# Wider aggregation window, four-slot x staging in the node projection pass, and a new vector-engine order in the final layer norm

A Trainium2 kernel in raw Bass, reviewed for correctness before it was run.

## The reference

~~~python
import numpy as np
import jax
import jax.numpy as jnp
def _softmax(x, axis=-1):
    return jax.nn.softmax(x, axis=axis)
def _gelu(x):
    return jax.nn.gelu(x, approximate=True)
def _silu(x):
    return jax.nn.silu(x)
def _sigmoid(x):
    return jax.nn.sigmoid(x)
def _layernorm(x, axis=-1, eps=1e-05):
    m = jnp.mean(x, axis=axis, keepdims=True)
    v = jnp.var(x, axis=axis, keepdims=True)
    return (x - m) / jnp.sqrt(v + eps)
def _scatter_add(tgt, idx, src, axis=0):
    return tgt.at[idx].add(src)
def _segment_sum(src, seg, n):
    return jax.ops.segment_sum(src, seg, n)
kernel_name = 'mk_gnn_resnorm_d1_gnn_r8_727a1e'
def setup_inputs(seed: int=0):
    np.random.seed(seed)
    _w = jnp.asarray
    def _rec_inputs():
        import jax
        import jax.numpy as jnp
        _gk = jax.random.key(seed)
        x = -0.000202 + 1 * jax.random.normal(jax.random.fold_in(_gk, 1), (12500, 128), jnp.float32)
        _s = jax.random.randint(jax.random.fold_in(_gk, 2), (100000,), 0, 12500, jnp.int32)
        _d = jax.random.randint(jax.random.fold_in(_gk, 3), (100000,), 0, 12500, jnp.int32)
        _loop = jnp.arange(12500, dtype=jnp.int32)
        src = jnp.concatenate([_s, _d, _loop])
        dst = jnp.concatenate([_d, _s, _loop])
        _o = jnp.argsort(dst, stable=True)
        src = src[_o]
        dst = dst[_o]
        edge_attr_16 = 0.00028786 + 0.999816 * jax.random.normal(jax.random.fold_in(_gk, 11), (212500, 16), jnp.float32)
        return (x, src, dst, edge_attr_16)
    x, src, dst, edge_attr_16 = _rec_inputs()
    def _L0_gnn_setup():
        import jax, jax.numpy as jnp
        import numpy as np
        BN_EPS = 1e-05
        def _bn(x, gamma, beta):
            m = jnp.mean(x, axis=0)
            v = jnp.var(x, axis=0)
            return (x - m) * jax.lax.rsqrt(v + BN_EPS) * gamma + beta
        key = jax.random.key(seed)
        ks = jax.random.split(key, 12)
        N, E, D, ED = (6250, 75000, 128, 16)
        s = lambda k, sh: jax.random.normal(k, sh, dtype=jnp.float32) * 0.05
        return {'h': jax.random.normal(ks[0], (N, D), dtype=jnp.float32), 'edge_index': jax.random.randint(ks[1], (2, E), 0, N, dtype=jnp.int64), 'edge_attr': jax.random.normal(ks[2], (E, ED), dtype=jnp.float32), 'ee_w1': s(ks[3], (ED, D)), 'ee_b1': jnp.zeros((D,), jnp.float32), 'ee_g1': jnp.ones((D,), jnp.float32), 'ee_bb1': jnp.zeros((D,), jnp.float32), 'ee_w2': s(ks[4], (D, D)), 'ee_b2': jnp.zeros((D,), jnp.float32), 'mlp_w1': s(ks[5], (D, D)), 'mlp_b1': jnp.zeros((D,), jnp.float32), 'mlp_g1': jnp.ones((D,), jnp.float32), 'mlp_bb1': jnp.zeros((D,), jnp.float32), 'mlp_w2': s(ks[6], (D, D)), 'mlp_b2': jnp.zeros((D,), jnp.float32), 'mlp_g2': jnp.ones((D,), jnp.float32), 'mlp_bb2': jnp.zeros((D,), jnp.float32)}
    _L0_gnn_all = _L0_gnn_setup()
    _L0_gnn_in = {k: v for k, v in _L0_gnn_all.items() if k in ('ee_w1', 'ee_b1', 'ee_g1', 'ee_bb1', 'ee_w2', 'ee_b2', 'mlp_w1', 'mlp_b1', 'mlp_g1', 'mlp_bb1', 'mlp_w2', 'mlp_b2', 'mlp_g2', 'mlp_bb2')}
    del _L0_gnn_all
    return {'x': x, 'src': src, 'dst': dst, 'edge_attr_16': edge_attr_16, 'L0_gnn_ee_w1': _L0_gnn_in['ee_w1'], 'L0_gnn_ee_b1': _L0_gnn_in['ee_b1'], 'L0_gnn_ee_g1': _L0_gnn_in['ee_g1'], 'L0_gnn_ee_bb1': _L0_gnn_in['ee_bb1'], 'L0_gnn_ee_w2': _L0_gnn_in['ee_w2'], 'L0_gnn_ee_b2': _L0_gnn_in['ee_b2'], 'L0_gnn_mlp_w1': _L0_gnn_in['mlp_w1'], 'L0_gnn_mlp_b1': _L0_gnn_in['mlp_b1'], 'L0_gnn_mlp_g1': _L0_gnn_in['mlp_g1'], 'L0_gnn_mlp_bb1': _L0_gnn_in['mlp_bb1'], 'L0_gnn_mlp_w2': _L0_gnn_in['mlp_w2'], 'L0_gnn_mlp_b2': _L0_gnn_in['mlp_b2'], 'L0_gnn_mlp_g2': _L0_gnn_in['mlp_g2'], 'L0_gnn_mlp_bb2': _L0_gnn_in['mlp_bb2']}
def reference(x, src, dst, edge_attr_16, L0_gnn_ee_w1, L0_gnn_ee_b1, L0_gnn_ee_g1, L0_gnn_ee_bb1, L0_gnn_ee_w2, L0_gnn_ee_b2, L0_gnn_mlp_w1, L0_gnn_mlp_b1, L0_gnn_mlp_g1, L0_gnn_mlp_bb1, L0_gnn_mlp_w2, L0_gnn_mlp_b2, L0_gnn_mlp_g2, L0_gnn_mlp_bb2):
    import jax
    import jax.numpy as jnp
    def _L0_gnn_ref(h, edge_index, edge_attr, ee_w1, ee_b1, ee_g1, ee_bb1, ee_w2, ee_b2, mlp_w1, mlp_b1, mlp_g1, mlp_bb1, mlp_w2, mlp_b2, mlp_g2, mlp_bb2):
        import jax, jax.numpy as jnp
        import numpy as np
        BN_EPS = 1e-05
        def _bn(x, gamma, beta):
            m = jnp.mean(x, axis=0)
            v = jnp.var(x, axis=0)
            return (x - m) * jax.lax.rsqrt(v + BN_EPS) * gamma + beta
        N = h.shape[0]
        src, dst = (edge_index[0], edge_index[1])
        e = jax.nn.relu(_bn(edge_attr @ ee_w1 + ee_b1, ee_g1, ee_bb1)) @ ee_w2 + ee_b2
        agg_edge = jax.ops.segment_sum(e, dst, num_segments=N)
        h = h + agg_edge
        neigh = jax.ops.segment_sum(h[src], dst, num_segments=N)
        z = h + neigh
        z = jax.nn.relu(_bn(z @ mlp_w1 + mlp_b1, mlp_g1, mlp_bb1))
        z = jax.nn.relu(_bn(z @ mlp_w2 + mlp_b2, mlp_g2, mlp_bb2))
        return z
    edge_index = jnp.stack([src, dst])
    x = _layernorm(x + _L0_gnn_ref(x, edge_index, edge_attr_16, L0_gnn_ee_w1, L0_gnn_ee_b1, L0_gnn_ee_g1, L0_gnn_ee_bb1, L0_gnn_ee_w2, L0_gnn_ee_b2, L0_gnn_mlp_w1, L0_gnn_mlp_b1, L0_gnn_mlp_g1, L0_gnn_mlp_bb1, L0_gnn_mlp_w2, L0_gnn_mlp_b2, L0_gnn_mlp_g2, L0_gnn_mlp_bb2), axis=-1)
    return x
_drawn_inputs = setup_inputs
def setup_inputs(seed=0):
    import zlib
    import numpy as np
    out = dict(_drawn_inputs(seed))
    spreads = {'L0_gnn_ee_b1': (0.0, 0.1),
     'L0_gnn_ee_g1': (1.0, 0.2),
     'L0_gnn_ee_bb1': (0.0, 0.1),
     'L0_gnn_ee_b2': (0.0, 0.1),
     'L0_gnn_mlp_b1': (0.0, 0.1),
     'L0_gnn_mlp_g1': (1.0, 0.2),
     'L0_gnn_mlp_bb1': (0.0, 0.1),
     'L0_gnn_mlp_b2': (0.0, 0.1),
     'L0_gnn_mlp_g2': (1.0, 0.2),
     'L0_gnn_mlp_bb2': (0.0, 0.1)}
    factors = {}
    for name, (base, spread) in spreads.items():
        noise = np.random.default_rng([zlib.crc32(name.encode()), seed]).standard_normal(out[name].shape)
        drawn = base * np.exp(spread * noise) if base else spread * noise
        out[name] = jnp.asarray(drawn.astype(out[name].dtype))
    for name, factor in factors.items():
        out[name] = (out[name] * factor).astype(out[name].dtype)
    return out
~~~

## The kernel before

This version passed the check below.

Parts that the change does not touch are left out, as marked.

~~~python
from contextlib import ExitStack
import numpy as np
import concourse.bass as bass
from concourse import mybir
F32, F32R, I32, BF16 = mybir.dt.float32, mybir.dt.float32r, mybir.dt.int32, mybir.dt.bfloat16
ALU = mybir.AluOpType
ACT = mybir.ActivationFunctionType
AX_X = mybir.AxisListType.X
P = 128
N, E, D, ED = 12500, 212500, 128, 16
EPS = 1e-5
GROUP_TILES = 8
GROUP_EDGES = GROUP_TILES * P
GROUPS = -(-E // GROUP_EDGES)
TILES = GROUPS * GROUP_TILES
WINDOW = 80
ROUNDS_ALL = -(-N // WINDOW)
NT = ROUNDS_ALL * WINDOW + WINDOW
NO_NODE = 1 << 20
PAIR = 2
PARTS = 4
BODY = 4
BODIES = GROUPS // BODY
GROUP_COLS = GROUP_EDGES // PAIR
GRAM_COLS, GRAM_SLOTS = 1024, 4
GRAM_LOADS = TILES * ED // GRAM_COLS
GRAM_BODIES = GRAM_LOADS // GRAM_SLOTS
GRAM_REST = GRAM_LOADS % GRAM_SLOTS
CHUNK = 512
CHUNKS = N // CHUNK
TAIL = N - CHUNKS * CHUNK
PER = 4
BASE_ROWS = GROUPS // 2
assert GROUPS % BODY == 0 and TILES * ED % GRAM_COLS == 0 and CHUNKS % 12 == 0 and TAIL % PER == 0
def wait(engine, semaphore, value):
    if isinstance(value, int) and value <= 0:
        return
    engine.wait_ge(semaphore, value)
def build(nc, a):
    with ExitStack() as ctx:
        def sb(name, shape, dt=F32):
            return ctx.enter_context(nc.sbuf_tensor(name, shape, dt))
        def sem(name):
            return ctx.enter_context(nc.semaphore(name))
        table = sb("table", [P, 2, NT])
        rows = sb("rows", [P, 4, GROUP_TILES * D])
        onehot = sb("onehot", [P, 2, GROUP_TILES, WINDOW])
        ea = sb("ea", [P, 2, 2 * GROUP_COLS])
        ea_high = sb("ea_high", [P, 2, GROUP_COLS], F32R)
# ... lines 50 to 52 left out
        rel = sb("rel", [P, TILES])
        idx = sb("idx", [P, 2, 2 * GROUP_TILES], I32)
        iota = sb("iota_sb", [P, WINDOW])
        ident = sb("ident_sb", [P, P])
        block_mask = sb("block_mask_sb", [P, P])
        fold = sb("fold_sb", [P, ED])
        ones = sb("ones", [P, P])
        eps = sb("eps", [P, 1])
        ones_bf = sb("ones_bf", [P, P], BF16)
        ee_w1bd = sb("ee_w1bd_sb", [P, PAIR * D])
        ee_w1f = sb("ee_w1f", [P, PAIR * D])
        ee_w1high = sb("ee_w1high", [P, PAIR * D], F32R)
        ee_w1parts = sb("ee_w1parts", [P, PAIR * D], F32R)
        ee_shift = sb("ee_shift", [P, D])
        ee_negshift = sb("ee_negshift", [P, D])
        shift_col = sb("shift_col", [P, 1])
        per_edge = sb("per_edge", [P, 1])
        low_rows = sb("low_rows_sb", [P, 2])
        ee_w1 = sb("ee_w1_sb", [ED, D])
        ee_w2 = sb("ee_w2_sb", [D, D])
        mlp_w1 = sb("mlp_w1_sb", [D, D])
        mlp_w2 = sb("mlp_w2_sb", [D, D])
        rowvec = sb("rowvec", [P, 3, D])
        colvec = sb("colvec", [P, 7])
        stage_x = sb("stage_x", [P, 2, CHUNK])
        stage_h = sb("stage_h", [P, 2, CHUNK])
        stage_o = sb("stage_o", [P, 2, CHUNK])
        part = sb("part", [P, GRAM_LOADS, ED])
        part1 = sb("part1", [P, ED])
        gram = sb("gram", [P, P])
        gram1 = sb("gram1", [P, ED])
        mean_row = sb("mean_row", [1, ED])
        mean_col = sb("mean_col", [ED, 1])
        cov = sb("cov", [ED, ED])
        cov1 = sb("cov1", [ED, ED])
        prod = sb("prod", [ED, 2, D])
        bnrow = sb("bnrow", [P, 5, D])
        base_min = sb("base_min", [BASE_ROWS, 2])
        base0 = sb("base0", [P, GROUPS])
        base = sb("base", [P, GROUPS])
        base_i = sb("base_i", [1, GROUPS], I32)
        wide = sb("wide", [P, 4])
        rounds_i = sb("rounds_i", [1, 1], I32)
        bn_parts = sb("bn_parts", [P, CHUNKS + 1, 6])
        bn_out = sb("bn_out", [P, 2, 2])
        bn_col = sb("bn_col", [P, 2, 4])
        summed = sb("summed", [P, 2, CHUNK])
        ln_parts = sb("ln_parts", [P, 6, PER, 6])
        ln_out = sb("ln_out", [P, 6, PER, 2])
        ln_root = sb("ln_root", [P, 6, PER])
        ln_rstd = sb("ln_rstd", [P, 6, 2, PER])
        ps = ctx.enter_context(nc.psum_tensor("ps", [P, 8, 512], F32))
        base_dram = nc.dram_tensor("base_scratch", (GROUPS,), F32, kind="Internal").ap()
        h_dram = nc.dram_tensor("h_scratch", (N, D), F32, kind="Internal").ap()
        weights_in, dst_in, groups_in, base_out, base_in = (
            sem(n) for n in ("weights_in", "dst_in", "groups_in", "base_out", "base_in"))
        gram_in = [sem(f"gram_in{s}") for s in range(GRAM_SLOTS)]
        gram_summed, gram_done = sem("gram_summed"), sem("gram_done")
        base_ready, step, pe_step, cleared = sem("base_ready"), sem("step"), sem("pe_step"), sem("cleared")
        root_ready, checked = sem("root_ready"), sem("checked")
        WEIGHTS = 13 + 7
        def rewind(dve):
            dve.tensor_scalar(base[:], base0[:], wide[:, 2:3], None, ALU.mult)
        with nc.Block() as block:
            @block.sync
            def _(sp):
                def load(s, n):
                    sp.dma_start(rows[:, s, 0:GRAM_COLS],
                                 a["edges"][:, bass.ds(n * GRAM_COLS, GRAM_COLS)]).then_inc(gram_in[s], 16)
                def reload(s, i):
                    sp.wait_ge(gram_done, i * GRAM_SLOTS + (s + 1 - GRAM_SLOTS))
                    sp.wait_ge(gram_summed, i * GRAM_SLOTS + (s + 1 - GRAM_SLOTS))
                    load(s, i * GRAM_SLOTS + s)
                for s in range(GRAM_SLOTS):
                    load(s, s)
                sp.dma_start(table[0:BASE_ROWS, 1, 0:2 * GROUP_EDGES].bitcast(I32),
                             a["dst_groups"].rearrange("(r two) e -> r (two e)", two=2)).then_inc(groups_in, 16)
                sp.dma_start(dst_i[:], a["dst_tiles"]).then_inc(dst_in, 16)
# ... lines 131 to 136 left out
            def _(act):
                for t, n in ((ident, "ident"), (iota, "iota"), (block_mask, "block_mask"), (fold, "fold"),
                             (ee_w1bd, "ee_w1bd"), (low_rows, "low_rows"), (ee_w1, "ee_w1"), (ee_w2, "ee_w2"),
                             (mlp_w1, "mlp_w1"), (mlp_w2, "mlp_w2")):
                    act.dma_start(t[:], a[n]).then_inc(weights_in, 16)
# ... lines 142 to 155 left out
            def _(pool):
                pool.memset(eps[:], EPS).then_inc(cleared, 1)
                pool.memset(ones[:], 1.0).then_inc(cleared, 1)
                pool.memset(ones_bf[:], 1.0).then_inc(cleared, 1)
                pool.memset(table[:, 0, :], 0.0).then_inc(cleared, 1)
                pool.wait_ge(base_ready, 1)
                pool.memset(table[:, 1, :], 0.0).then_inc(cleared, 1)
                pool.wait_ge(base_in, 16)
                pool.wait_ge(base_ready, 2)
# ... lines 165 to 170 left out
                pool.wait_ge(checked, 2)
                pool.tensor_scalar(rel[:], rel[:], float(WINDOW), None, ALU.is_ge).then_inc(checked, 1)
                pool.wait_ge(checked, 3)
                pool.tensor_tensor(rel[:], rel[:], dst_i[:].bitcast(F32), ALU.mult).then_inc(checked, 1)
            @block.tensor
            def _(pe):
# ... lines 177 to 195 left out
                pe.matmul(ps[:, 2, 8:9], ones[:], wide[:, 0:1], start=True, stop=True)
                pe.matmul(ps[:, 3, 0:ED], gram[:], fold[:], start=True, stop=True).then_inc(pe_step, 1)
                pe.wait_ge(step, 5)
                pe.matmul(ps[0:ED, 4, 0:ED], fold[:], gram1[:], start=True, stop=True)
                pe.matmul(ps[0:ED, 5, 0:ED], mean_row[:], mean_row[:], start=True, stop=True).then_inc(pe_step, 1)
                pe.wait_ge(step, 7)
                pe.matmul(ps[0:ED, 6, 0:D], cov[:], ee_w1[:], start=True, stop=True).then_inc(pe_step, 1)
                pe.wait_ge(step, 9)
                pe.matmul(ps[:, 7, 0:D], ones[0:ED, :], prod[:, 0, :], start=True, stop=True)
                pe.matmul(ps[:, 7, D:2 * D], ones[0:ED, :], prod[:, 1, :], start=True, stop=True
                          ).then_inc(pe_step, 1)
                pe.wait_ge(step, 15)
                pe.matmul(ps[:, 0, 0:1], ee_shift[0:1, :], ones[0:1, 0:1], start=True, stop=True).then_inc(pe_step, 1)
                pe.wait_ge(step, 18)
                pe.matmul(ps[:, 1, 0:1], ee_w2[:], shift_col[:], start=True, stop=True).then_inc(pe_step, 1)
            @block.vector
            def _(dve):
# ... lines 213 to 222 left out
                def sum_slot(s, i):
                    dve.wait_ge(gram_in[s], 16 * (i + 1))
                    dve.tensor_reduce(part[:, bass.ds(i * GRAM_SLOTS + s, 1), :],
                                      rows[:, s, 0:GRAM_COLS].rearrange("p (n c) -> p c n", c=ED),
                                      AX_X, ALU.add).then_inc(gram_summed, 1)
                with dve.Fori(0, GRAM_BODIES) as i:
                    for s in range(GRAM_SLOTS):
# ... lines 230 to 290 left out
        def window_sums(dve, kinds):
            def make_onehot(g, u):
                wait(dve, sums_done, g - 1)
                dve.tensor_tensor(onehot[:, u % 2],
                                  iota[:].unsqueeze(1).broadcast_to([P, GROUP_TILES, WINDOW]),
                                  rel[:, bass.ds(g * GROUP_TILES, GROUP_TILES)].unsqueeze(2)
                                  .broadcast_to([P, GROUP_TILES, WINDOW]), ALU.is_equal).then_inc(onehot_done, 1)
            def clamp(g, u):
                dve.wait_ge(features_done, g + 1)
                wait(dve, sums_done, g - 1)
                b = 2 * (u % 2)
                dve.tensor_tensor(rows[:, u % 2, :].rearrange("p (t d) -> p t d", d=D),
# ... lines 303 to 305 left out
            def add_window(g, u):
                at = dve.value_load(base_i[0:1, bass.ds(g, 1)], min_val=0, max_val=NT - WINDOW)
                dve.wait_ge(sums_done, g + 1)
                wait(dve, added, g)
                here = table[:, 0:kinds, bass.ds(at, WINDOW)]
                dve.tensor_tensor(here, here, ps[:, 4 + 2 * (u % 2):4 + 2 * (u % 2) + kinds, 0:WINDOW], ALU.add
# ... lines 312 to 325 left out
            body(BODIES - 1, last=True)
            dve.tensor_scalar(base[:], base[:], float(WINDOW), None, ALU.add)
        nc.all_engine_barrier()
        rounds = nc.values_load(rounds_i[0:1, 0:1], min_val=1, max_val=ROUNDS_ALL)
        with nc.Fori(0, rounds):
            open_round()
            with nc.Block() as block:
                @block.sync
                def _(sp):
                    def load(i, s):
                        for part in range(PARTS):
                            sp.dma_start(ea[part * PAIR * ED:(part + 1) * PAIR * ED, s, :],
                                         a["edges_t"][:, bass.ds((i * 2 + s) * 2 * GROUP_COLS, 2 * GROUP_COLS)]
                                         ).then_inc(ea_in[s], 16)
                    load(0, 0)
                    load(0, 1)
                    with sp.Fori(1, BODIES) as i:
                        for s in range(2):
                            sp.wait_ge(parts_done, i * BODY + (2 * s - 2))
                            load(i, s)
                @block.scalar
                def _(act):
                    def high(i, u):
                        if u % 2 == 0:
                            act.wait_ge(ea_in[u // 2], 16 * PARTS * (i + 1))
                        wait(act, parts_done, i * BODY + (u - 1))
                        act.activation(ea_high[:, u % 2, :], ea[:, u // 2, (u % 2) * GROUP_COLS:(u % 2 + 1) * GROUP_COLS],
                                       ACT.Copy, scale=low_rows[:, 0:1]).then_inc(high_done, 1)
# ... lines 354 to 359 left out
                def _(pool):
                    def split(i, u):
                        wait(pool, features_done, i * BODY + (u - 1))
                        pool.wait_ge(high_done, i * BODY + u + 1)
                        pool.tensor_tensor(ea_parts[:, u % 2, :],
# ... lines 365 to 372 left out
                def _(pe):
                    def features(g, u):
                        wait(pe, clamped, g - 1)
                        pe.wait_ge(parts_done, g + 1)
                        for pair in range(GROUP_TILES // PAIR):
                            mm = pe.matmul(ps[:, 2 * (u % 2) + pair // 2, (pair % 2) * PAIR * D:(pair % 2 + 1) * PAIR * D],
                                           ea_parts[:, u % 2, pair * P:(pair + 1) * P], ee_w1parts[:],
                                           start=True, stop=True)
                        mm.then_inc(features_done, 1)
                    def sums(g, u):
                        wait(pe, added, g - 1)
                        pe.wait_ge(onehot_done, g + 1)
                        for t in range(GROUP_TILES):
                            pe.matmul(ps[:, 5 + 2 * (u % 2), 0:WINDOW], ones_bf[:],
                                      onehot[:, u % 2, t, :].bitcast(BF16)[:, 1:2 * WINDOW:2],
                                      start=(t == 0), stop=(t == GROUP_TILES - 1))
                        pe.wait_ge(clamped, g + 1)
                        for t in range(GROUP_TILES):
                            mm = pe.matmul(ps[:, 4 + 2 * (u % 2), 0:WINDOW], rows[:, u % 2, t * D:(t + 1) * D],
                                           onehot[:, u % 2, t, :], start=(t == 0), stop=(t == GROUP_TILES - 1))
                        mm.then_inc(sums_done, 1)
                    def body(i, last=False):
                        for u in range(BODY):
                            g = i * BODY + u
                            if not (last and u == BODY - 1):
                                features(g + 1, u + 1)
                            sums(g, u)
                    features(0, 0)
                    body(0)
                    with pe.Fori(1, BODIES - 1) as i:
                        body(i)
                    body(BODIES - 1, last=True)
                @block.vector
                def _(dve):
                    window_sums(dve, kinds=2)
        x_in, h_out = [sem("x_in0"), sem("x_in1")], [sem("h_out0"), sem("h_out1")]
        projected, h_half, h_ready, h_kept, turned, h_copied = (
            sem(n) for n in ("projected", "h_half", "h_ready", "h_kept", "turned", "h_copied"))
        def over_chunks(engine, step_of, slots=2):
            for s in range(slots):
                step_of(s, s, CHUNK)
            with engine.Fori(1, CHUNKS // slots) as i:
                for s in range(slots):
                    step_of(i * slots + s, s, CHUNK)
            step_of(CHUNKS, CHUNKS % slots, TAIL)
        def between(c, s, n):
            pass
        def lagging(engine, stages, slots):
            def step_of(c, s, n):
                for k, stage in enumerate(stages):
                    if isinstance(c, int) and c < k:
                        break
                    stage(c - k, (s - k) % slots, n if k == 0 else CHUNK)
            over_chunks(engine, step_of, slots=slots)
            for late in range(1, len(stages)):
                for k in range(late, len(stages)):
                    c = CHUNKS + late - k
                    stages[k](c, c % slots, TAIL if c == CHUNKS else CHUNK)
        def uses(c, s):
            return (c // 2) * 16 if isinstance(c, int) else (c - s) * 8
        def turn(pe, bank, source, n):
            for k in range(PER):
                tr = pe.transpose(ps[0:n // PER, bank, k * D:(k + 1) * D], source[:, k:n:PER], ident[:])
            return tr
        def rows_of(dram, c, n):
            return dram[bass.ds(c * CHUNK, n), :].rearrange("(p k) d -> p (k d)", k=PER)
        with nc.Block() as block:
            @block.sync
            def _(sp):
                def load(c, s, n):
                    wait(sp, h_ready, c - 1)
                    sp.dma_start(stage_x[:, s, 0:n], a["x_t"][:, bass.ds(c * CHUNK, n)]).then_inc(x_in[s], 16)
                def store(c, s, n):
                    sp.wait_ge(h_copied, c + 1)
                    sp.dma_start(rows_of(h_dram, c, n), stage_o[0:n // PER, s, :]).then_inc(h_out[s], 16)
                lagging(sp, [load, between, store], slots=2)
                sp.wait_ge(h_out[0], 16 * (CHUNKS // 2 + 1))
                sp.wait_ge(h_out[1], 16 * (CHUNKS // 2))
            @block.tensor
            def _(pe):
                def project(c, s, n):
                    wait(pe, h_half, c - 1)
                    pe.matmul(ps[:, s, 0:n], ee_w2[:], table[:, 0, bass.ds(c * CHUNK, n)], start=True, stop=True
                              ).then_inc(projected, 1)
                    if not (isinstance(c, int) and c == 0):
                        turn_h(c - 1, 1 - s, CHUNK)
                def turn_h(c, s, n):
                    pe.wait_ge(h_ready, c + 1)
                    wait(pe, h_copied, c - 1)
                    turn(pe, 2 + s, stage_h[:, s, :], n).then_inc(turned, 1)
                over_chunks(pe, project)
                turn_h(CHUNKS, 0, TAIL)
            @block.vector
            def _(dve):
                def combine(c, s, n):
                    dve.wait_ge(projected, c + 1)
                    wait(dve, turned, c - 1)
                    wait(dve, h_kept, c - 1)
                    dve.scalar_tensor_tensor(stage_h[:, s, 0:n], table[:, 1, bass.ds(c * CHUNK, n)], per_edge[:, 0:1],
                                             ps[:, s, 0:n], ALU.mult, ALU.add).then_inc(h_half, 1)
                    dve.wait_ge(x_in[s], uses(c, s) + 16)
                    dve.wait_ge(h_half, c + 1)
                    dve.tensor_tensor(stage_h[:, s, 0:n], stage_h[:, s, 0:n], stage_x[:, s, 0:n], ALU.add
                                      ).then_inc(h_ready, 1)
                over_chunks(dve, combine)
                rewind(dve)
            @block.scalar
            def _(act):
                def keep(c, s, n):
                    act.wait_ge(h_ready, c + 1)
                    act.copy(table[:, 0, bass.ds(c * CHUNK, n)], stage_h[:, s, 0:n]).then_inc(h_kept, 1)
                    act.wait_ge(turned, c + 1)
                    wait(act, h_out[s], uses(c, s))
                    act.copy(stage_o[0:n // PER, s, :], ps[0:n // PER, 2 + s, :]).then_inc(h_copied, 1)
                over_chunks(act, keep)
        with nc.Fori(0, rounds):
            open_round()
            with nc.Block() as block:
                @block.sync
                def _(sp):
                    def load(i, s):
                        sp.dma_start(idx[:, s, :], a["src_tiles"][:, bass.ds((i * 2 + s) * 2 * GROUP_TILES,
                                                                             2 * GROUP_TILES)]).then_inc(idx_in[s], 16)
                    load(0, 0)
                    load(0, 1)
                    with sp.Fori(1, BODIES) as i:
                        for s in range(2):
                            sp.wait_ge(gathered[2 * s], i * (16 * GROUP_TILES))
                            sp.wait_ge(gathered[2 * s + 1], i * (16 * GROUP_TILES))
                            load(i, s)
                @block.gpsimd
                def _(pool):
                    def body(i):
                        for u in range(BODY):
                            if u % 2 == 0:
                                pool.wait_ge(idx_in[u // 2], 16 * (i + 1))
                            wait(pool, sums_done, i * BODY + (u - 3))
                            pool.sem_inc(gathering, 1)
                            for t in range(GROUP_TILES):
                                k = (u % 2) * GROUP_TILES + t
                                pool.indirect_dma_start(
                                    rows[:, u, t * D:(t + 1) * D], None, h_dram,
                                    bass.IndirectOffsetOnAxis(ap=idx[:, u // 2, k:k + 1], axis=0)
                                ).then_inc(gathered[u], 16)
                    body(0)
# ... lines 518 to 520 left out
                def _(pe):
                    def body(i):
                        for u in range(BODY):
                            g = i * BODY + u
                            wait(pe, added, g - 1)
                            pe.wait_ge(onehot_done, g + 1)
                            pe.wait_ge(gathered[u], (i + 1) * (16 * GROUP_TILES))
                            for t in range(GROUP_TILES):
                                mm = pe.matmul(ps[:, 4 + 2 * (u % 2), 0:WINDOW], rows[:, u, t * D:(t + 1) * D],
                                               onehot[:, u % 2, t, :], start=(t == 0), stop=(t == GROUP_TILES - 1))
                            mm.then_inc(sums_done, 1)
# ... lines 532 to 535 left out
                def _(dve):
                    window_sums(dve, kinds=1)
        made, kept, stats, ready, bn_root = ([sem(f"{n}{k}") for k in range(2)]
                                    for n in ("made", "kept", "stats", "bn_ready", "bn_root"))
        relued = sem("relued")
        z, y1, y2 = table[:, 0], table[:, 1], table[:, 0]
        for layer in range(2):
            weight, bias = (mlp_w1, 1) if layer == 0 else (mlp_w2, 4)
            source, out = (z, y1) if layer == 0 else (y1, y2)
            with nc.Block() as block:
                @block.tensor
                def _(pe, layer=layer, weight=weight, source=source):
                    def dense(c, s, n):
                        wait(pe, kept[layer], c - 3)
                        if layer:
                            pe.wait_ge(relued, c + 1)
                        moving = stage_h[:, s % 2, 0:n] if layer else source[:, bass.ds(c * CHUNK, n)]
                        pe.matmul(ps[:, s, 0:n], weight[:], moving, start=True, stop=True).then_inc(made[layer], 1)
                    over_chunks(pe, dense, slots=4)
                @block.scalar
                def _(act, layer=layer, bias=bias, source=source, out=out):
                    def relu(c, s, n):
                        wait(act, made[1], c - 1)
                        act.activation(stage_h[:, s % 2, 0:n], source[:, bass.ds(c * CHUNK, n)], ACT.Relu,
                                       bias=bn_col[:, 0, 3:4], scale=bn_col[:, 0, 1:2]).then_inc(relued, 1)
                    def keep(c, s, n):
                        act.wait_ge(made[layer], c + 1)
                        act.activation(out[:, bass.ds(c * CHUNK, n)], ps[:, s, 0:n], ACT.Identity,
                                       bias=colvec[:, bias:bias + 1]).then_inc(kept[layer], 1)
                    def relu_and_keep(c, s, n):
                        relu(c, s, n)
                        if not (isinstance(c, int) and c == 0):
                            keep(c - 1, (s - 1) % 4, CHUNK)
                    if layer:
                        over_chunks(act, relu_and_keep, slots=4)
                        keep(CHUNKS, CHUNKS % 4, TAIL)
                    else:
                        over_chunks(act, keep, slots=4)
                    act.wait_ge(ready[layer], 1)
                    act.activation(bn_col[:, layer, 2:3], bn_out[:, layer, 1:2], ACT.Sqrt, bias=eps[:]
                                   ).then_inc(bn_root[layer], 1)
                @block.vector
                def _(dve, layer=layer, bias=bias, out=out):
                    def measure(c, s, n):
                        dve.wait_ge(kept[layer], c + 1)
                        dve.bn_stats(bn_parts[:, bass.ds(c, 1), :].rearrange("p o s -> p (o s)"),
                                     out[:, bass.ds(c * CHUNK, n)]).then_inc(stats[layer], 1)
                    over_chunks(dve, measure)
                    dve.wait_ge(stats[layer], CHUNKS + 1)
                    k = [0]
                    def link(ins):
                        k[0] += 1
                        ins.then_inc(ready[layer], 1)
                        dve.wait_ge(ready[layer], k[0])
                    link(dve.bn_aggr(bn_out[:, layer, :], bn_parts[:]))
                    dve.wait_ge(bn_root[layer], 1)
                    link(dve.reciprocal(bn_col[:, layer, 0:1], bn_col[:, layer, 2:3]))
                    link(dve.tensor_tensor(bn_col[:, layer, 1:2], bn_col[:, layer, 0:1],
                                           colvec[:, bias + 1:bias + 2], ALU.mult))
                    link(dve.tensor_tensor(bn_col[:, layer, 2:3], bn_out[:, layer, 0:1],
                                           bn_col[:, layer, 1:2], ALU.mult))
                    link(dve.tensor_tensor(bn_col[:, layer, 3:4], colvec[:, bias + 2:bias + 3],
                                           bn_col[:, layer, 2:3], ALU.subtract))
        xr_in, out_done = [sem("xr_in0"), sem("xr_in1")], [sem("out0"), sem("out1")]
        relu2, residual, turned2, ln_stat, measured, rooted, ln_ready, normed = (
            sem(n) for n in ("relu2", "residual", "turned2", "ln_stat", "measured", "rooted", "ln_ready", "normed"))
        ln_inverse = sem("ln_inverse")
        SLOTS = 6
        with nc.Block() as block:
            @block.sync
            def _(sp):
                def load(c, s, n):
                    wait(sp, residual, c - 1)
                    sp.dma_start(stage_x[:, s % 2, 0:n], a["x_t"][:, bass.ds(c * CHUNK, n)]).then_inc(xr_in[s % 2], 16)
                def store(c, s, n):
                    sp.wait_ge(normed, c + 1)
                    sp.dma_start(rows_of(a["out"], c, n), stage_o[0:n // PER, s % 2, :]).then_inc(out_done[s % 2], 16)
                lagging(sp, [load, between, between, between, between, store], SLOTS)
                sp.wait_ge(out_done[0], 16 * (CHUNKS // 2 + 1))
                sp.wait_ge(out_done[1], 16 * (CHUNKS // 2))
            @block.gpsimd
            def _(pool):
                def add_x(c, s, n):
                    pool.wait_ge(relu2, c + 1)
                    pool.wait_ge(xr_in[s % 2], uses(c, s % 2) + 16)
                    wait(pool, turned2, c - 1)
                    pool.tensor_tensor(summed[:, s % 2, 0:n], stage_h[:, s % 2, 0:n], stage_x[:, s % 2, 0:n], ALU.add
                                       ).then_inc(residual, 1)
                over_chunks(pool, add_x, slots=SLOTS)
            @block.tensor
            def _(pe):
                def to_rows(c, s, n):
                    pe.wait_ge(residual, c + 1)
                    wait(pe, normed, c - (SLOTS - 1))
                    turn(pe, s, summed[:, s % 2, :], n).then_inc(turned2, 1)
                over_chunks(pe, to_rows, slots=SLOTS)
            @block.vector
            def _(dve):
                def measure(c, s, n):
                    q = n // PER
                    dve.wait_ge(turned2, c + 1)
                    for k in range(PER):
                        ins = dve.bn_stats(ln_parts[0:q, s, k, :], ps[0:q, s, k * D:(k + 1) * D])
                    ins.then_inc(ln_stat, 1)
                def invert(c, s, n):
                    q = n // PER
                    dve.wait_ge(rooted, c + 1)
                    dve.reciprocal(ln_rstd[0:q, s, 0, :], ln_root[0:q, s, :]).then_inc(ln_inverse, 1)
                def aggregate(c, s, n):
                    q = n // PER
                    dve.wait_ge(ln_stat, c + 1)
                    if not isinstance(c, int) or c >= 3:
                        invert(c - 3, (s - 3) % SLOTS, CHUNK)
                    for k in range(PER):
                        ins = dve.bn_aggr(ln_out[0:q, s, k, :], ln_parts[0:q, s, k, :])
                    ins.then_inc(measured, 1)
                def shift(c, s, n):
                    q = n // PER
                    dve.wait_ge(ln_inverse, c + 1)
                    dve.scalar_tensor_tensor(ln_rstd[0:q, s, 1, :], ln_out[0:q, s, :, 0], -1.0, ln_rstd[0:q, s, 0, :],
                                             ALU.mult, ALU.mult).then_inc(ln_ready, 1)
                def step_of(c, s, n):
                    measure(c, s, n)
                    aggregate(c, s, n)
                    if not isinstance(c, int) or c >= 3:
                        shift(c - 3, (s - 3) % SLOTS, CHUNK)
                over_chunks(dve, step_of, slots=SLOTS)
                for c in (CHUNKS - 2, CHUNKS - 1, CHUNKS):
                    n = TAIL if c == CHUNKS else CHUNK
                    invert(c, c % SLOTS, n)
                    shift(c, c % SLOTS, n)
            @block.scalar
            def _(act):
                def relu(c, s, n):
                    wait(act, residual, c - 1)
                    act.activation(stage_h[:, s % 2, 0:n], y2[:, bass.ds(c * CHUNK, n)], ACT.Relu,
                                   bias=bn_col[:, 1, 3:4], scale=bn_col[:, 1, 1:2]).then_inc(relu2, 1)
                def root(c, s, n):
                    q = n // PER
                    act.wait_ge(measured, c + 1)
                    act.activation(ln_root[0:q, s, :], ln_out[0:q, s, :, 1], ACT.Sqrt, bias=eps[0:q, :]
                                   ).then_inc(rooted, 1)
                def normalize(c, s, n):
                    q = n // PER
                    act.wait_ge(ln_ready, c + 1)
                    wait(act, out_done[s % 2], uses(c, s % 2))
                    for k in range(PER):
                        ins = act.activation(stage_o[0:q, s % 2, k * D:(k + 1) * D], ps[0:q, s, k * D:(k + 1) * D],
                                             ACT.Identity, bias=ln_rstd[0:q, s, 1, k:k + 1],
                                             scale=ln_rstd[0:q, s, 0, k:k + 1])
                    ins.then_inc(normed, 1)
                lagging(act, [relu, between, root, between, normalize], SLOTS)
def kernel(x, src, dst, edge_attr_16, L0_gnn_ee_w1, L0_gnn_ee_b1, L0_gnn_ee_g1, L0_gnn_ee_bb1, L0_gnn_ee_w2,
           L0_gnn_ee_b2, L0_gnn_mlp_w1, L0_gnn_mlp_b1, L0_gnn_mlp_g1, L0_gnn_mlp_bb1, L0_gnn_mlp_w2,
# ... lines 690 to 692 left out
    def laid(v):
        return np.ascontiguousarray(v)
    padded = TILES * P
    x, src, dst, edges = (np.asarray(v) for v in (x, src, dst, edge_attr_16))
# ... lines 697 to 710 left out
    arrays = {
# ... lines 712 to 715 left out
        "edges_t": laid(edges_p.reshape(TILES // PAIR, PAIR, P, ED).transpose(1, 3, 0, 2)
                        .reshape(PAIR * ED, TILES // PAIR * P)),
        "ee_w1bd": laid(w1bd.reshape(P, PAIR * D)), "low_rows": laid(low.reshape(P, 2)), "ee_w1": laid(w1), "ee_w2": laid(L0_gnn_ee_w2),
        "mlp_w1": laid(L0_gnn_mlp_w1), "mlp_w2": laid(L0_gnn_mlp_w2),
        "ee_b1": laid(L0_gnn_ee_b1), "ee_g1": laid(L0_gnn_ee_g1), "ee_bb1": laid(L0_gnn_ee_bb1),
# ... lines 721 to 723 left out
        "ident": eye, "iota": laid(np.tile(np.arange(WINDOW, dtype=np.float32), (P, 1))),
        "block_mask": laid(np.kron(np.eye(P // ED, dtype=np.float32), np.ones((ED, ED), np.float32))),
        "fold": laid(np.tile(np.eye(ED, dtype=np.float32), (P // ED, 1))),
    }
    nc = bacc.Bacc("TRN2", target_bir_lowering=False, num_devices=1)
    aps = {n: nc.dram_tensor(f"in_{n}", v.shape, mybir.dt.from_np(v.dtype), kind="ExternalInput").ap()
           for n, v in arrays.items()}
    aps["out"] = nc.dram_tensor("out_0", (N, D), F32, kind="ExternalOutput").ap()
    build(nc, aps)
    r = run_bass_kernel_spmd(nc, [{f"in_{n}": v for n, v in arrays.items()}], core_ids=[0])
    return r.results[0]["out_0"]
~~~

## The change

The change widens the one-hot aggregation window from 80 to 96 nodes, so that each group of 1024 sorted edges fits one window with more slack. The pass that forms `h` prefetches `x_t` through four staging slots with one semaphore each, while the projection banks, `stage_h` and `stage_o` stay double buffered. In the final layer norm the vector engine finishes the reciprocal and shift of chunk `c - 3` before it measures chunk `c`, so the scalar engine can normalize earlier. A `sem_inc` between the statistics wait and the `bn_aggr` run takes the place of the reciprocal that stood there.

~~~diff
--- before.py
+++ after.py
@@ -12,9 +12,9 @@
 GROUP_TILES = 8
 GROUP_EDGES = GROUP_TILES * P
 GROUPS = -(-E // GROUP_EDGES)
 TILES = GROUPS * GROUP_TILES
-WINDOW = 80
+WINDOW = 96
 ROUNDS_ALL = -(-N // WINDOW)
 NT = ROUNDS_ALL * WINDOW + WINDOW
 NO_NODE = 1 << 20
 PAIR = 2
@@ -73,9 +73,9 @@
         mlp_w1 = sb("mlp_w1_sb", [D, D])
         mlp_w2 = sb("mlp_w2_sb", [D, D])
         rowvec = sb("rowvec", [P, 3, D])
         colvec = sb("colvec", [P, 7])
-        stage_x = sb("stage_x", [P, 2, CHUNK])
+        stage_x = sb("stage_x", [P, 4, CHUNK])
         stage_h = sb("stage_h", [P, 2, CHUNK])
         stage_o = sb("stage_o", [P, 2, CHUNK])
         part = sb("part", [P, GRAM_LOADS, ED])
         part1 = sb("part1", [P, ED])
@@ -404,9 +404,9 @@
                     body(BODIES - 1, last=True)
                 @block.vector
                 def _(dve):
                     window_sums(dve, kinds=2)
-        x_in, h_out = [sem("x_in0"), sem("x_in1")], [sem("h_out0"), sem("h_out1")]
+        x_in, h_out = [sem(f"x_in{s}") for s in range(4)], [sem("h_out0"), sem("h_out1")]
         projected, h_half, h_ready, h_kept, turned, h_copied = (
             sem(n) for n in ("projected", "h_half", "h_ready", "h_kept", "turned", "h_copied"))
         def over_chunks(engine, step_of, slots=2):
             for s in range(slots):
@@ -427,10 +427,10 @@
             for late in range(1, len(stages)):
                 for k in range(late, len(stages)):
                     c = CHUNKS + late - k
                     stages[k](c, c % slots, TAIL if c == CHUNKS else CHUNK)
-        def uses(c, s):
-            return (c // 2) * 16 if isinstance(c, int) else (c - s) * 8
+        def uses(c, s, slots=2):
+            return (c // slots) * 16 if isinstance(c, int) else (c - s) * (16 // slots)
         def turn(pe, bank, source, n):
             for k in range(PER):
                 tr = pe.transpose(ps[0:n // PER, bank, k * D:(k + 1) * D], source[:, k:n:PER], ident[:])
             return tr
@@ -439,53 +439,53 @@
         with nc.Block() as block:
             @block.sync
             def _(sp):
                 def load(c, s, n):
-                    wait(sp, h_ready, c - 1)
+                    wait(sp, h_ready, c - 3)
                     sp.dma_start(stage_x[:, s, 0:n], a["x_t"][:, bass.ds(c * CHUNK, n)]).then_inc(x_in[s], 16)
                 def store(c, s, n):
                     sp.wait_ge(h_copied, c + 1)
-                    sp.dma_start(rows_of(h_dram, c, n), stage_o[0:n // PER, s, :]).then_inc(h_out[s], 16)
-                lagging(sp, [load, between, store], slots=2)
+                    sp.dma_start(rows_of(h_dram, c, n), stage_o[0:n // PER, s % 2, :]).then_inc(h_out[s % 2], 16)
+                lagging(sp, [load, between, store], slots=4)
                 sp.wait_ge(h_out[0], 16 * (CHUNKS // 2 + 1))
                 sp.wait_ge(h_out[1], 16 * (CHUNKS // 2))
             @block.tensor
             def _(pe):
                 def project(c, s, n):
                     wait(pe, h_half, c - 1)
-                    pe.matmul(ps[:, s, 0:n], ee_w2[:], table[:, 0, bass.ds(c * CHUNK, n)], start=True, stop=True
+                    pe.matmul(ps[:, s % 2, 0:n], ee_w2[:], table[:, 0, bass.ds(c * CHUNK, n)], start=True, stop=True
                               ).then_inc(projected, 1)
                     if not (isinstance(c, int) and c == 0):
-                        turn_h(c - 1, 1 - s, CHUNK)
+                        turn_h(c - 1, (s - 1) % 4, CHUNK)
                 def turn_h(c, s, n):
                     pe.wait_ge(h_ready, c + 1)
                     wait(pe, h_copied, c - 1)
-                    turn(pe, 2 + s, stage_h[:, s, :], n).then_inc(turned, 1)
-                over_chunks(pe, project)
-                turn_h(CHUNKS, 0, TAIL)
+                    turn(pe, 2 + s % 2, stage_h[:, s % 2, :], n).then_inc(turned, 1)
+                over_chunks(pe, project, slots=4)
+                turn_h(CHUNKS, CHUNKS % 4, TAIL)
             @block.vector
             def _(dve):
                 def combine(c, s, n):
                     dve.wait_ge(projected, c + 1)
                     wait(dve, turned, c - 1)
                     wait(dve, h_kept, c - 1)
-                    dve.scalar_tensor_tensor(stage_h[:, s, 0:n], table[:, 1, bass.ds(c * CHUNK, n)], per_edge[:, 0:1],
-                                             ps[:, s, 0:n], ALU.mult, ALU.add).then_inc(h_half, 1)
-                    dve.wait_ge(x_in[s], uses(c, s) + 16)
+                    dve.scalar_tensor_tensor(stage_h[:, s % 2, 0:n], table[:, 1, bass.ds(c * CHUNK, n)], per_edge[:, 0:1],
+                                             ps[:, s % 2, 0:n], ALU.mult, ALU.add).then_inc(h_half, 1)
+                    dve.wait_ge(x_in[s], uses(c, s, 4) + 16)
                     dve.wait_ge(h_half, c + 1)
-                    dve.tensor_tensor(stage_h[:, s, 0:n], stage_h[:, s, 0:n], stage_x[:, s, 0:n], ALU.add
+                    dve.tensor_tensor(stage_h[:, s % 2, 0:n], stage_h[:, s % 2, 0:n], stage_x[:, s, 0:n], ALU.add
                                       ).then_inc(h_ready, 1)
-                over_chunks(dve, combine)
+                over_chunks(dve, combine, slots=4)
                 rewind(dve)
             @block.scalar
             def _(act):
                 def keep(c, s, n):
                     act.wait_ge(h_ready, c + 1)
-                    act.copy(table[:, 0, bass.ds(c * CHUNK, n)], stage_h[:, s, 0:n]).then_inc(h_kept, 1)
+                    act.copy(table[:, 0, bass.ds(c * CHUNK, n)], stage_h[:, s % 2, 0:n]).then_inc(h_kept, 1)
                     act.wait_ge(turned, c + 1)
-                    wait(act, h_out[s], uses(c, s))
-                    act.copy(stage_o[0:n // PER, s, :], ps[0:n // PER, 2 + s, :]).then_inc(h_copied, 1)
-                over_chunks(act, keep)
+                    wait(act, h_out[s % 2], uses(c, s % 2))
+                    act.copy(stage_o[0:n // PER, s % 2, :], ps[0:n // PER, 2 + s % 2, :]).then_inc(h_copied, 1)
+                over_chunks(act, keep, slots=4)
         with nc.Fori(0, rounds):
             open_round()
             with nc.Block() as block:
                 @block.sync
@@ -598,9 +598,9 @@
                                            bn_col[:, layer, 2:3], ALU.subtract))
         xr_in, out_done = [sem("xr_in0"), sem("xr_in1")], [sem("out0"), sem("out1")]
         relu2, residual, turned2, ln_stat, measured, rooted, ln_ready, normed = (
             sem(n) for n in ("relu2", "residual", "turned2", "ln_stat", "measured", "rooted", "ln_ready", "normed"))
-        ln_inverse = sem("ln_inverse")
+        ln_inverse, aggregating = sem("ln_inverse"), sem("aggregating")
         SLOTS = 6
         with nc.Block() as block:
             @block.sync
             def _(sp):
@@ -643,10 +643,9 @@
                     dve.reciprocal(ln_rstd[0:q, s, 0, :], ln_root[0:q, s, :]).then_inc(ln_inverse, 1)
                 def aggregate(c, s, n):
                     q = n // PER
                     dve.wait_ge(ln_stat, c + 1)
-                    if not isinstance(c, int) or c >= 3:
-                        invert(c - 3, (s - 3) % SLOTS, CHUNK)
+                    dve.sem_inc(aggregating, 1)
                     for k in range(PER):
                         ins = dve.bn_aggr(ln_out[0:q, s, k, :], ln_parts[0:q, s, k, :])
                     ins.then_inc(measured, 1)
                 def shift(c, s, n):
@@ -654,12 +653,13 @@
                     dve.wait_ge(ln_inverse, c + 1)
                     dve.scalar_tensor_tensor(ln_rstd[0:q, s, 1, :], ln_out[0:q, s, :, 0], -1.0, ln_rstd[0:q, s, 0, :],
                                              ALU.mult, ALU.mult).then_inc(ln_ready, 1)
                 def step_of(c, s, n):
+                    if not isinstance(c, int) or c >= 3:
+                        invert(c - 3, (s - 3) % SLOTS, CHUNK)
+                        shift(c - 3, (s - 3) % SLOTS, CHUNK)
                     measure(c, s, n)
                     aggregate(c, s, n)
-                    if not isinstance(c, int) or c >= 3:
-                        shift(c - 3, (s - 3) % SLOTS, CHUNK)
                 over_chunks(dve, step_of, slots=SLOTS)
                 for c in (CHUNKS - 2, CHUNKS - 1, CHUNKS):
                     n = TAIL if c == CHUNKS else CHUNK
                     invert(c, c % SLOTS, n)
~~~

## The check

The check is the build for the chip, then a run in the instruction-level simulator with its race detector on. The run must end, and the outputs must be finite and agree with the reference within bounds. The ways it can end:

A. it passes
B. a data race: two accesses to the same memory (SBUF, PSUM or DRAM) that nothing orders, a PSUM bank conflict among them
C. a semaphore race: a wait that different increments can meet, or an increment or clear that is not ordered with a wait and can change what the wait sees
D. deadlock or hang: instructions wait on each other for ever, whether the build finds the cycle, the simulator stops, or the run times out
E. NaN or inf turns up in an output or on the way
F. wrong values: finite, but they differ from the reference by more than the check allows
G. a read of memory that was never written or still holds another tile's data, or an access out of bounds
H. the build refuses the kernel: no space, an operand or instruction that the hardware rules do not allow, or a check of the builder such as low-precision accumulation
I. the chip stops the program with an error

## The review, before the run

**stage_x, four slots.** SP writes slot `c % 4` and DVE reads it in the second op of `combine`.
- Reuse: `wait(sp, h_ready, c - 3)`. The previous reader is `combine(c-4)`, whose increment brings `h_ready` to `c-3`. This is exact. Chunks 0 to 3 need no wait.
- Arrival: `uses(c, s, 4) + 16`. In the loop `c = 4i + s`, so `(c - s) * 4 = 16i`, plus 16. The tail, c=24 and s=0, waits for 112. Slot 0 receives chunks 0, 4, ..., 24, which is seven loads or 112.
- Load `c` is issued only after `combine(c-4)` consumed that slot's semaphore, so each `x_in[s]` has one DMA in flight.

**stage_h, stage_o and banks 0 to 3 stay at two slots, now `s % 2`.**
- `turn_h(c - 1, (s - 1) % 4, CHUNK)` has the parity of `c-1`. The last call is `turn_h(CHUNKS, CHUNKS % 4, TAIL)`, which is slot 0.
- Bank `c % 2` is rewritten after `h_half >= c-1`, and bank `2 + c % 2` after `h_copied >= c-1`. Both name chunk `c-2`.
- `stage_h` is rewritten after `turned` and `h_kept` reach `c-1`.
- `uses(c, s % 2)` for s=2 gives `(4i+2)*8 = 32i+16`, and s=3 gives the same. That equals `16*(c//2)`.
- `lagging` with four slots ends with store(22, slot 2), store(23, slot 3) and store(24, slot 0, TAIL). `h_out` then totals 13 and 12 stores, as the two final waits require.

**Progress there.** SP runs load `c`, then store `c-2`. Store `c-2` needs `keep(c-2)`, which needs `combine(c-2)` and the older load `c-2`. The `stage_o` wait in `keep(c-2)` concerns store `c-4`, issued two steps earlier. There is no cycle.

**Final norm order.** DVE step `c` is now invert(c-3), shift(c-3), measure(c), aggregate(c).
- `invert(c-3)` needs root(c-3), at ACT step `c-1`. Its `measured` value comes from DVE step `c-3`. The preceding normalize(c-6) needs shift(c-6), also from DVE step `c-3`. `relu(c-1)` needs only `residual >= c-2`. None of these needs measure(c), so there is no deadlock.
- `ln_rstd` slot `(c-3) % 6` was last read by normalize(c-9). `to_rows(c-3)` waited for `normed >= c-8`, and DVE saw `turned2 >= c-2` at step `c-3`.
- `ln_out` slot `c % 6`: shift(c-6) leads to normalize(c-6), `normed`, to_rows(c) and the `turned2` wait in measure(c). Aggregate still follows measure.
- `ln_parts` reuse is ordered through `measured` and the earlier `rooted` wait.
- `ln_root` is overwritten by ACT after normalize(c-6), which implies invert(c-6).
- shift still waits on `ln_inverse` for its read of the reciprocal.
- Normalize of older chunks and measure(c) use different banks. A difference of six is ordered through PE.
- The tail step inverts chunk 21 in slot 3, and the closing loop covers 22, 23 and 24. Nothing is skipped or repeated.
- `aggregating` is incremented only by the vector engine's `sem_inc` and is never waited on or cleared, so it cannot race. `pool` already has a `sem_inc` in the same place, between its waits and a run of instructions.

**WINDOW = 96.** `ROUNDS_ALL` is 131, covering 12576 columns, and `NT` is 12672. The largest start, `NT - WINDOW = 12576`, exceeds every node id, so the slice stays inside `table`. Mean degree is 17, so 1024 edges span about 60 nodes and one round suffices. The iota input and tile both use `WINDOW`. The 96-column sums fit a bank, and the extra columns only add zeros.

**Space.** The additions are 4096 (`stage_x`), 1024 (`onehot`), 256 (`table`) and 64 (`iota`) bytes per partition. The visible tensors, with `ea_parts` and `dst_i` estimated, total about 195.5 kB. The Trainium skill's SBUF page gives about 208 KiB usable, or 212,992 bytes. The omitted allocation lines would need about 17 kB more to overflow.

**Least trust.** SBUF space and the unseen uses of `WINDOW` deserve the least, since part of both is not shown. The reordered norm comes next.

A 0.86, B 0.04, C 0.02, D 0.02, E 0.01, F 0.02, G 0.01, H 0.02, I 0.00

Forecast: A

## The result

The version passed the check.

## Which parts matter

Each of these was run through the same check:

- the change without its part at lines 408 to 432 (from `x_in, h_out = [sem("x_in0"), sem("x_in1")], [sem("h_out0"), sem("h_out`) of the kernel before: was refused by the build ("IndexError: list index out of range /   line 426, in lagging: over_chunks(engine, step_of, slots=slots) /   line 413, in over_chunks: step_of(s, s, CHUNK)")
- the change without its part at lines 443 to 448 (from `wait(sp, h_ready, c - 1)`) of the kernel before: deadlocked ("DeadlockException: Deadlock detected! / simulate(): machine quiescent with 6 timeline(s) still parked — deadlock: /   core 0 I-1356: parked on SemWait { wait: SyncWait { sync_type: semaphore, id: 141, ant_name: Some("h_ready"), wait_mode: sem_ge_imm, wait_value: Some(3), wait_reg: None }, receive_overhead_ns: 12 }")
- the change without its part at lines 471 to 487 (from `dve.scalar_tensor_tensor(stage_h[:, s, 0:n], table[:, 1, bass.ds(c * C`) of the kernel before: deadlocked ("DeadlockException: Deadlock detected! / simulate(): machine quiescent with 5 timeline(s) still parked — deadlock: /   core 0 I-1433: parked on SemWait { wait: SyncWait { sync_type: semaphore, id: 141, ant_name: Some("h_ready"), wait_mode: sem_ge_reg, wait_value: None, wait_reg: Some("PE_tmp_1423") }, receive_overhead_ns: 12 }")

## Why

**Four `stage_x` slots.** SP writes slot `c % 4` and DVE reads it in the second op of `combine`.
- Arrival: `dve.wait_ge(x_in[s], uses(c, s, 4) + 16)`. In the loop `c = 4i + s`, so the wait is for `16i + 16`. The tail, chunk 24 in slot 0, waits for 112, which is seven loads of 16.
- Reuse: `wait(sp, h_ready, c - 3)` names `combine(c-4)`, the slot's previous reader. So each `x_in[s]` has one load in flight. The Trainium skill's page on DMA says only the full 16 means the data has landed, and that one semaphore per in-flight slot is the safe form.

**What the runs with a part left out decide.** The semaphore list, the loader and the consumer must change together.
- With two semaphores kept, `load` at slot 2 indexes past the `x_in` list. The build refused with the `IndexError`, in the unrolled `step_of(s, s, CHUNK)`.
- With the old SP part, loads raise only `x_in[0]` and `x_in[1]`. In DVE's order `combine(0)` and `combine(1)` pass. `combine(2)` then waits on `x_in[2]`, which nothing raises, before its `h_ready` increment. `h_ready` stays at 2. The reported waiter wants 3, which fits `turn_h(2)` or `keep(2)`; the message names no engine.
- With the old DVE and ACT part, chunks 2 and 3 pass on the loads of chunks 4 and 5, so they would add the wrong x. `combine(4)` then waits for `x_in[0]` at 48, which only `load(8)` gives. In SP's order `store(4)` stands before `load(8)` and waits for `h_copied` at 5. That needs `keep(4)`, which needs `h_ready` at 5, the increment after DVE's wait. The cycle is closed. The reported register `PE_tmp_1423` fits `turn_h(4)`, which also wants 5.

**Two-slot buffers under a four-slot index.** `stage_h`, `stage_o` and banks 0 to 3 use `s % 2`, and their waits still name chunk `c-2`. In `wait(act, h_out[s % 2], uses(c, s % 2))` slots 2 and 3 both give `32i + 16`, which is `16 * (c // 2)`. Leaving off the 4 in `uses(c, s, 4)` would make `combine(2)` wait for 32 on `x_in[2]`. `load(6)` would have to supply that, and it stands after `store(2)`, which needs `combine(2)`; not run.

**Final norm.** `invert(c-3)` and `shift(c-3)` now come before `measure(c)`.
- `invert` waits on `root(c-3)`, whose `measured` value comes from the aggregate of step `c-3`. ACT's earlier `normalize(c-6)` needs `shift(c-6)`, also in step `c-3`. Nothing there needs `measure(c)`.
- `ln_rstd` is safe because `to_rows(c-3)` waited for `normed` at `c-8`, which covers `normalize(c-9)`, and `measure(c-3)` waited on that transpose.
- `shift` now directly follows `invert`, so its `dve.wait_ge(ln_inverse, c + 1)` carries the read of the reciprocal. The skill's VectorE page says program order alone does not make such a read safe. Dropping the wait was not run.
- `aggregating` is incremented and no shown line waits on it.

**Window.** 131 rounds of 96 give `NT` = 12672. The largest start is 12576, so the slice ends inside `table`, and 96 columns fit a bank.

**Not settled.** No run isolates the window, the PE part, the norm order or the `sem_inc`. They rest on the one pass and on the reading above. No run shows what the `sem_inc` is good for.

## On a chip

The pass does not show whether the deeper prefetch, the wider window or the new norm order makes the kernel faster on a chip; nothing shown times any of them. That the `x_in` waits also hold on silicon rests on the skill's DMA page, which measured that all data had landed at the full 16.

## The review in hindsight

The forecast was right. The step that decided it was the pair of counts for `stage_x`: "This is exact. Chunks 0 to 3 need no wait." for reuse, and "Slot 0 receives chunks 0, 4, ..., 24, which is seven loads or 112." for arrival. Two of the runs with a part left out deadlock on the arrival side, where the loads no longer raise what the consumer awaits, and the third is refused because the `x_in` list is too short for the slot index; so the review put its counting where the change is sharpest.

The parity checks for `stage_h`, `stage_o` and the banks, and the progress argument for SP, agree with the code. The progress argument used the same chain through `h_copied` and `h_ready` that closes into a cycle in the last of the three runs.

The norm section gave an ordering for each `ln_` buffer that is reused and for the banks. The space estimate was left open with a stated margin, and the build accepted the kernel.

## What to carry to other kernels

When a staging ring goes from two slots to four, change the semaphore list, the producer's slot index and free wait, and the consumer's slot index and count together. Here three such parts, each put back alone, gave a refused build or a deadlock. For each slot, work out which load raises the semaphore to the awaited value, then check in the issuing engine's order that nothing before that load waits on the consumer step that awaits it, or on a later one. Where other buffers keep the old depth, check their wait formulas with the reduced index.
